# A change to a kernel

A Trainium2 kernel in raw Bass. Each change is traced through the code before it is run; then its result is given, and at the end why.

## The inputs

From the reference program:

~~~python
kernel_name = 'mk_flamingo_gated_d1_seqx_r8_4a3276'
~~~

The reference program's inputs, by name, type and shape:

~~~text
x: float32 [8, 128, 256]
ctx_2048: float32 [8, 128, 256]
g_xattn: float32 [1]
g_ffn: float32 [1]
L0_xattn_wq: float32 [256, 256]
L0_xattn_bq: float32 [256]
L0_xattn_wkv: float32 [512, 256]
L0_xattn_bkv: float32 [512]
L0_xattn_wp: float32 [256, 256]
L0_xattn_bp: float32 [256]
L0_ffn_gate_weight: float32 [64, 256]
L0_ffn_Wg: float32 [64, 176, 256]
L0_ffn_Wu: float32 [64, 176, 256]
L0_ffn_Wd: float32 [64, 256, 176]
L0_ffn_Sg: float32 [352, 256]
L0_ffn_Su: float32 [352, 256]
L0_ffn_Sd: float32 [256, 352]
~~~

## The kernel

This version passes the check below. Parts that the changes do not touch are left out, as marked.

~~~python
import concourse.bass as bass
from concourse import mybir
from contextlib import ExitStack
import numpy as np
P = 128
TILES, TOK, D = 8, 128, 256
T = TILES * TOK
HALF = T // 2
KC = D // P
HEADS, DH = 16, 16
VW = 32
ROWG = 4
HPC = HEADS // KC
EXPERTS, GROUPS, TOPG, TOPK = 64, 8, 3, 6
GSIZE = EXPERTS // GROUPS
CAP = 96
M = 176
MR = M - P
WG = 2 * M
ODD_AT = 64
MAINW = KC * WG + D
MS = 352
SCH = [(0, 128), (128, 128), (256, 96)]
ROW = D + EXPERTS
ROWS = T + 2 * P
RANK = 16
SUMMED = 4
LASTROW = TOPK * T + EXPERTS * CAP
PARTS = LASTROW + EXPERTS
LOGIT_BANK = (7, 6)
SD_BANK = (4, 5, 6, 3)
SD_ORDER = (1, 0, 3, 2)
NORM2 = ((0, 4), (4, 7), (7, 8))
H_BANK = (0, 1, 4, 5)
V_BANK = (4, 6, 7, 4)
UNIT_BUF = 4
ST_BANK = 2
Y_BANK = (7,) * (TILES - 2) + (5, 5)
RING = 8
PAIRS = RING // 2
GBUF = 8
OBUF = 8
BEHIND = 3
EPS = 1e-5
ROUND = 12582912.0
LOWEST = -87.33
MARK, CHOSEN = 1.0, 2.0
SCALE = 1.0 / float(np.sqrt(DH))
def gated_block(nc, a, out):
    f32, bf16, u32 = mybir.dt.float32, mybir.dt.bfloat16, mybir.dt.uint32
    ALU, ACT, AX = mybir.AluOpType, mybir.ActivationFunctionType, mybir.AxisListType
    ctx = ExitStack()
    with ctx:
        def sb(name, shape, dt=f32):
            return ctx.enter_context(nc.sbuf_tensor(name, shape, dt))
        def sem(name):
            return ctx.enter_context(nc.semaphore(name))
        def dram(name, shape, dt=f32):
            return nc.dram_tensor(name, shape, dt, kind="Internal").ap()
        table = dram("table", (ROWS, ROW))
        parts = dram("parts", (PARTS, D))
        def carver(arena):
            at = [0]
            def cut(n, parts=P):
                at[0] += n
                return arena[0:parts, at[0] - n:at[0]]
            return cut
        stream = sb("stream", [P, 20 * T])
        cut = carver(stream)
# ... lines 70 to 73 left out
        cut = carver(stream)
        wmain, wrem = [], []
        for _ in range(2):
# ... lines 77 to 79 left out
        wdn = [w[:, KC * WG:] for w in wmain]
        cut = carver(stream)
        ranked = [cut(TOPK * D) for _ in range(TILES)]
        scratch = sb("scratch", [P, 10880])
        cut = carver(scratch)
        xqT = cut(KC * T).rearrange("p (k t) -> p k t", k=KC)
        w_rows, w_fix = [cut(4 * D).rearrange("p (c h) -> p c h", c=4) for _ in range(2)]
# ... lines 87 to 89 left out
        cut = carver(scratch)
# ... lines 91 to 93 left out
        lists = cut(2 * EXPERTS, CAP)
        first, once = [cut(CAP, CAP) for _ in range(2)]
        slots = cut(EXPERTS, CAP)
        cut(T - 3 * EXPERTS - 2 * CAP)
        overT = cut(T, EXPERTS)
        logit, pexp, over = [cut(TILES * EXPERTS).rearrange("p (b e) -> p b e", b=TILES) for _ in range(3)]
        eout = cut(TILES * (EXPERTS + 8 - TOPK)).rearrange("p (b e) -> p b e", b=TILES)
        sup = [cut(512) for _ in range(2)]
        cut = carver(scratch)
        orow = [cut(D, CAP) for _ in range(OBUF)]
        gxT = [cut(KC * CAP).rearrange("p (k t) -> p k t", k=KC) for _ in range(2)]
        silu, hid = [[cut(M, CAP) for _ in range(2)] for _ in range(2)]
        hidT = [cut(CAP) for _ in range(4)]
        hidR = [cut(CAP, ODD_AT + MR) for _ in range(2)]
        lastrow = cut(D, EXPERTS)
        cut = carver(scratch[:, 7 * T:])
        gx = [cut(ROW, CAP) for _ in range(GBUF)]
        x = sb("x", [P, TILES, D])
        xn = sb("xn", [P, TILES, D])
        xq = sb("xq", [P, TILES, D])
        ctxT = sb("ctxT", [P, KC, T])
        hT = ctxT
        wp_int = sb("wp_int", [P, 2, D], bf16)
        wqT = sb("wqT", [P, KC, D])
# ... lines 118 to 121 left out
        tg = sb("tg", [P, 2])
# ... lines 123 to 128 left out
        ident = sb("ident", [P, P])
        identb = sb("identb", [P, P], bf16)
        before = sb("before", [P, P])
        beforeb = sb("beforeb", [P, P], bf16)
        lowerb = sb("lowerb", [P, P], bf16)
        onesb = sb("onesb", [P, P], bf16)
        onesf = sb("onesf", [P, P])
        slotc = sb("slotc", [P, 2 + 2 * EXPERTS + 2])
        rowbase, spare = slotc[:, 2:2 + EXPERTS], slotc[:, 2 + EXPERTS:2 + 2 * EXPERTS]
        parity = slotc[:, 2 + 2 * EXPERTS:]
        tokv = xn[:, 0:4].rearrange("p b h -> p (b h)").rearrange("p (i t) -> p i t", i=2)
        zeros = sb("zeros", [P, 2 * ROW])
        stat = sb("stat", [P, TILES, 6])
        mv = sb("mv", [P, TILES, 2])
        veps = sb("veps", [P, TILES])
# ... lines 144 to 156 left out
        wscale = sb("wscale", [P, D])
        oq = sb("oq", [P, TILES, D], bf16)
        oT = [sb(f"oT{i}", [P, KC, P], bf16) for i in range(2)]
        rows = sb("rows", [P, TILES, ROW])
        gateT = sb("gateT", [P, KC, EXPERTS])
        lmax = sb("lmax", [P, TILES])
        total = sb("total", [P, TILES])
        rtotal = sb("rtotal", [P, TILES])
# ... lines 165 to 172 left out
        sel = sb("sel", [P, TILES, EXPERTS], bf16)
        selS = sb("selS", [P, HALF], bf16)
        last = sb("last", [P, 4])
# ... lines 176 to 179 left out
        sidx = sb("sidx", [CAP, EXPERTS], u32)
        sgu = sb("sgu", [P, KC, 2, MS])
        sdn = sb("sdn", [P, 3, D])
        gw = [sb(f"gw{i}", [CAP, 1]) for i in range(4)]
        psum = ctx.enter_context(nc.psum_tensor("psum", [P, 8, 512], f32))
        bank = [psum[:, i] for i in range(8)]
        got_x, got_x2, got_w, got_w2, got_ctx, got_ctx2, got_kv, got_small, got_const, got_gate, got_tokv, got_shared, got_reverse = [
# ... lines 187 to 195 left out
        got_ranked = [sem(f"got_ranked{b}") for b in range(TILES)]
# ... lines 197 to 211 left out
            sem(n) for n in ("oT_psum", "oT_done", "y_psum", "y1_done", "x2_done")]
        h_done, hT_psum, hT_done, logit_psum, shift_done, pexp_done = [
            sem(n) for n in ("h_done", "hT_psum", "hT_done", "logit_psum", "shift_done", "pexp_done")]
        wrow_done, sel_done, selT_psum, key_done, pos_psum, over_done, overT_psum, overT_done = [
            sem(n) for n in ("wrow_done", "sel_done", "selT_psum", "key_done", "pos_psum", "over_done",
                             "overT_psum", "overT_done")]
        selS_done, rank_psum, key_made = sem("selS_done"), sem("rank_psum"), sem("key_made")
        slotc_done, lists_done, lists_psum = sem("slotc_done"), sem("lists_done"), sem("lists_psum")
        order_done, slot_psum, idx_done = sem("order_done"), sem("slot_psum"), sem("idx_done")
        sup_done = sem("sup_done")
        sg_psum, sgate_done, sact_done, sd_psum, base_done = [
            sem(n) for n in ("sg_psum", "sgate_done", "sact_done", "sd_psum", "base_done")]
        gT_psum, gxT_done, up_psum, silu_done, hid_done, hidT_psum, hidT_done, down_psum, gw_done, orow_done, sidx_done = [
            sem(n) for n in ("gT_psum", "gxT_done", "up_psum", "silu_done", "hid_done", "hidT_psum", "hidT_done", "down_psum",
                             "gw_done", "orow_done", "sidx_done")]
        hidR_done = sem("hidR_done")
        corr_psum, sum_done, y_done = [sem(n) for n in ("corr_psum", "sum_done", "y_done")]
        FIRST, LAPS = PAIRS + 1, EXPERTS // RING - 2
        def main_slot(e):
            return e if e < RING else RING + e % RING
        def rem_slot(j):
            return j if j < PAIRS else PAIRS + j % PAIRS
# ... lines 234 to 237 left out
        def _(sp):
            sp.dma_start(x[:, 0:4], a["x"][:, 0:4]).then_inc(got_x, 16)
            sp.dma_start(x[:, 4:8], a["x"][:, 4:8]).then_inc(got_x2, 16)
            sp.dma_start(w_rows[:, 0:2], a["w_rows"][:, 0:2]).then_inc(got_w, 16)
            sp.dma_start(wkv[:, :, 0:D], a["wkv"][:, :, 0:D]).then_inc(got_kv, 16)
            sp.dma_start(ctxT[:, :, 0:512], a["ctxT"][:, :, 0:512]).then_inc(got_ctx, 16)
            sp.dma_start(ctxT[:, :, 512:T], a["ctxT"][:, :, 512:T]).then_inc(got_ctx2, 16)
            sp.dma_start(w_rows[:, 2:4], a["w_rows"][:, 2:4]).then_inc(got_w2, 16)
            sp.dma_start(wkv[:, :, D:2 * D], a["wkv"][:, :, D:2 * D]).then_inc(got_w2, 16)
            sp.dma_start(gateT[:], a["gateT"]).then_inc(got_gate, 16)
            sp.dma_start(reverse[:], a["reverse"]).then_inc(got_reverse, 16)
            sp.wait_ge(pool_set, 1)
            sp.dma_start(table[T:ROWS].rearrange("(p a) h -> p (a h)", p=P), zeros[:]).then_inc(table_out, 16)
            sp.dma_start(sgu[:], a["sgu"]).then_inc(got_shared, 16)
            sp.dma_start(sdn[:, 0:2], a["sdn"][0:2 * P].rearrange("(c p) h -> p c h", p=P)).then_inc(got_shared, 16)
            sp.dma_start(sdn[0:SCH[2][1], 2], a["sdn"][2 * P:MS]).then_inc(got_shared, 16)
            def load(e, r):
                sp.dma_start(wmain[r], a["wmain"][e]).then_inc(got_main[r], 16)
            def load_rem(j, r):
                sp.dma_start(wrem[r], a["wrem"][j]).then_inc(got_rem[r], 16)
            for e in range(RING):
                load(e, e)
                if e % 2:
                    load_rem(e // 2, e // 2)
            sp.dma_start(parts[0:TOPK * T].rearrange("(p a b) h -> p a (b h)", p=P, b=2),
                         zeros[:, 0:2 * D].unsqueeze(1).broadcast_to([P, TOPK * T // P // 2, 2 * D])).then_inc(parts_zero, 16)
            sp.wait_ge(oq_done, TILES)
            sp.dma_start(tokv, a["tokv"]).then_inc(got_tokv, 16)
            sp.wait_ge(pv_psum, TILES)
            for e in range(RING, 2 * RING):
                load(e, e)
                if e % 2:
                    load_rem(e // 2, e // 2)
            for b in range(0, TILES, 2):
                sp.wait_ge(wrow_done, 1 + b // 4)
                for n in (b, b + 1):
                    sp.dma_start(table[P * n:P * n + P], rows[:, n]).then_inc(table_out, 16)
            with sp.Fori(0, LAPS) as lap:
                for r in range(RING):
                    if r % 2 == 0:
                        sp.wait_ge(down_psum, lap * PAIRS + (PAIRS + r // 2 + 1))
                        sp.nop(nofuse=True)
                    e = bass.ds(lap * RING + (2 * RING + r), 1)
                    load_from = a["wmain"][e].squeeze(0)
                    sp.dma_start(wmain[RING + r], load_from).then_inc(got_main[RING + r], 16)
                    if r % 2:
                        j = bass.ds(lap * PAIRS + (2 * PAIRS + r // 2), 1)
                        sp.dma_start(wrem[PAIRS + r // 2], a["wrem"][j].squeeze(0)).then_inc(got_rem[PAIRS + r // 2], 16)
            for i in range(OBUF):
                sp.wait_ge(out_done[i], 16 * (EXPERTS // OBUF))
            sp.dma_start(lastrow, parts[LASTROW:LASTROW + EXPERTS]).then_inc(got_last, 16)
            for b in range(TILES):
                sp.dma_start(ranked[b], parts[TOPK * TOK * b:TOPK * TOK * (b + 1)].rearrange("(p k) h -> p (k h)", k=TOPK)).then_inc(got_ranked[b], 16)
            for b in range(TILES):
                sp.wait_ge(y_done, b + 1)
                sp.dma_start(out[b], xn[:, b]).then_inc(stored, 16)
            sp.wait_ge(stored, 16 * TILES)
        @block.gpsimd
        def _(pool):
# ... lines 297 to 323 left out
            def residual(m):
                pool.wait_ge(y1_done, m + 1)
                g.tensor_tensor(x[:, m], xq[:, m], x[:, m], ALU.add).then_inc(x2_done, 1)
# ... lines 327 to 357 left out
            pool.wait_ge(got_tokv, 16)
            pool.wait_ge(selS_done, 1)
            g.tensor_tensor(key2, selS[:], tokv[:, 1], ALU.mult).then_inc(key_done, 1)
            for u in range(3, 6):
                shared_hidden(u)
            def gather(e):
                g.indirect_dma_start(gx[e % GBUF], None, table, bass.IndirectOffsetOnAxis(gidx[:, e:e + 1], 0)).then_inc(got_rows[e % GBUF], 16)
            def scatter(e):
                pool.wait_ge(orow_done, e + 1)
                g.indirect_dma_start(parts, bass.IndirectOffsetOnAxis(sidx[:, e:e + 1], 0), orow[e % OBUF], None).then_inc(out_done[e % OBUF], 16)
            pool.wait_ge(table_out, 16 * (TILES + 1))
            pool.wait_ge(idx_done, 1)
            pool.wait_ge(sact_done, 6)
            for e in range(GBUF):
                gather(e)
            pool.wait_ge(parts_zero, 16)
            pool.wait_ge(sidx_done, 1)
            for e in range(EXPERTS + BEHIND):
                if e + GBUF < EXPERTS:
                    pool.wait_ge(gw_done, e + 1)
                    gather(e + GBUF)
                if e >= BEHIND:
                    scatter(e - BEHIND)
        @block.scalar
        def _(act):
            s = nc.scalar
            act.dma_start(bqk[:], a["bqk"]).then_inc(got_small, 16)
            act.dma_start(gates[:], a["gates"].broadcast_to([P, 2])).then_inc(got_small, 16)
            for i, t in enumerate((ident, before)):
                act.dma_start(t[:], a["consts"][:, P * i:P * i + P]).then_inc(got_const, 16)
            act.dma_start(slotc[:], a["consts"][:, 2 * P:]).then_inc(got_const, 16)
            for i in range(2):
                act.dma_start(bvp[:, i], a["bvp"][i:i + 1].broadcast_to([P, D])).then_inc(got_small, 16)
# ... lines 391 to 398 left out
            def normalise(b):
                s.activation(xn[:, b], x[:, b], ACT.Identity, bias=nmr[:, b:b + 1], scale=rstd[:, b:b + 1]).then_inc(xn_done, 1)
# ... lines 401 to 439 left out
            def second_norm(b):
                s.activation(rows[:, b, 0:D], x[:, b], ACT.Identity, bias=nmr[:, b:b + 1], scale=rstd[:, b:b + 1]).then_inc(h_done, 1)
# ... lines 442 to 444 left out
            def silu_gate(u):
                act.wait_ge(sg_psum, u + 1)
                if u >= 2:
                    act.wait_ge(sact_done, u - 1)
                n = SCH[u % 3][1]
                s.activation(sgate[u % 2][0:n], bank[2 * (u % 2)][0:n], ACT.Silu).then_inc(sgate_done, 1)
                s.activation(sup[u % 2][0:n], bank[2 * (u % 2) + 1][0:n], ACT.Copy).then_inc(sup_done, 1)
# ... lines 452 to 493 left out
            silu_gate(1)
            act.wait_ge(selT_psum, 1)
            s.activation(selS[:], bank[4][:, 0:HALF // 2].bitcast(bf16), ACT.Copy).then_inc(selS_done, 1)
            silu_gate(2)
            silu_gate(3)
            silu_gate(4)
            for j in range(2):
                act.wait_ge(overT_psum, j + 1)
                s.activation(overT[:, 512 * j:512 * j + 512], bank[7][0:EXPERTS], ACT.Copy).then_inc(overT_done, 1)
            silu_gate(5)
            def silu_of(e, r):
                act.wait_ge(up_psum, e + 1)
                s.activation(silu[r % 2], bank[2 + r % 2][0:CAP, 0:M], ACT.Silu).then_inc(silu_done, 1)
            def remainder(e, r):
                rows_at = ODD_AT * (r % 2)
                act.wait_ge(hidT_psum, e + 1)
                s.activation(hidR[r // 2 % 2][rows_at:rows_at + MR], bank[7][rows_at:rows_at + MR, CAP * (r % 2):CAP * (r % 2) + CAP], ACT.Copy).then_inc(hidR_done, 1)
            def rows_out(j, q, free):
                act.wait_ge(down_psum, j + 1)
                for i in range(2):
                    if free:
                        act.wait_ge(out_done[(2 * q + i) % OBUF], 16 * ((2 * q + i) // OBUF))
                    s.activation(orow[(2 * q + i) % OBUF], bank[4 + i][0:CAP, 0:D], ACT.Copy).then_inc(orow_done, 1)
            def pair(j, q, free):
                silu_of(j * 2, 2 * q)
                if q:
                    remainder(j * 2 - 1, 2 * q - 1)
                silu_of(j * 2 + 1, 2 * q + 1)
                remainder(j * 2, 2 * q)
                if q:
                    rows_out(j - 1, q - 1, free)
# ... lines 525 to 527 left out
                pair(j, j, True)
            remainder(EXPERTS - 1, EXPERTS - 1)
            rows_out(EXPERTS // 2 - 1, EXPERTS // 2 - 1, True)
        @block.vector
        def _(dve):
            v = nc.vector
            chain = [0]
            def link(ins):
                chain[0] += 1
                ins.then_inc(dve_chain, 1)
                dve.wait_ge(dve_chain, chain[0])
# ... lines 539 to 543 left out
            def stats(b, done):
                v.bn_stats(stat[:, b], x[:, b]).then_inc(done, 1)
# ... lines 546 to 632 left out
            STEPS = 3
# ... lines 634 to 651 left out
            def project(m):
                dve.wait_ge(y_psum, m + 1)
                v.scalar_tensor_tensor(out=xq_flat[:, bass.ds(m * D, D)], in0=bank[Y_BANK[m]][:, 0:D], scalar=osc[:, bass.ds(m, 1)],
                                       in1=wscale[:], op0=ALU.mult, op1=ALU.mult).then_inc(y1_done, 1)
# ... lines 656 to 665 left out
            def norm2_nmr(i):
                n = slice(*NORM2[i])
                dve.wait_ge(rstd_done, 2 + i)
                v.scalar_tensor_tensor(out=nmr[:, n], in0=mv[:, n, 0], scalar=-1.0, in1=rstd[:, n], op0=ALU.mult, op1=ALU.mult).then_inc(nmr_done, 1)
            def four(half):
                return slice(4 * half, 4 * half + 4)
            def shift_logits(half):
                n = four(half)
                from_bank = bank[LOGIT_BANK[half]][:].rearrange("p (b e) -> p b e", b=TILES)[:, n]
                dve.wait_ge(logit_psum, 2 * half + 2)
                link(v.tensor_reduce(lmax[:, n], from_bank, AX.X, ALU.max))
                link(v.tensor_tensor(logit[:, n], from_bank, lmax[:, n].unsqueeze(2).broadcast_to([P, 4, EXPERTS]), ALU.subtract))
                v.tensor_scalar(logit[:, n], logit[:, n], LOWEST, None, ALU.max).then_inc(shift_done, 1)
            def best_groups(half):
                n = four(half)
                dve.wait_ge(shift_done, half + 1)
                link(v.tensor_reduce(gbest[:, n, 0:GROUPS], logit[:, n].rearrange("p b (g e) -> p b g e", g=GROUPS), AX.X, ALU.max))
                for b in range(4 * half, 4 * half + 4):
                    i = v.max(g8[:, b], gbest[:, b, 0:GROUPS])
                link(i)
                link(v.tensor_copy(gtop[:, n, 0:TOPG], g8[:, n, 0:TOPG]))
            def candidates(half):
                n = four(half)
                for b in range(4 * half, 4 * half + 4):
                    i = v.match_replace(gout[:, b], gtop[:, b], gbest[:, b], CHOSEN)
                link(i)
                link(v.tensor_scalar(gcap[:, n], gout[:, n, 0:GROUPS], CHOSEN, LOWEST, ALU.is_lt, ALU.mult))
                link(v.tensor_tensor(cand[:, n, 0:EXPERTS].rearrange("p b (g e) -> p b g e", g=GROUPS), logit[:, n].rearrange("p b (g e) -> p b g e", g=GROUPS),
                                     gcap[:, n].unsqueeze(3).broadcast_to([P, 4, GROUPS, GSIZE]), ALU.min))
            def best_experts(half):
                n = four(half)
                for b in range(4 * half, 4 * half + 4):
                    i = v.max(e8[:, b], cand[:, b, 0:EXPERTS])
                link(i)
                link(v.tensor_copy(etop[:, n, 0:TOPK], e8[:, n, 0:TOPK]))
                for b in range(4 * half, 4 * half + 4):
                    i = v.match_replace(eout[:, b], etop[:, b], cand[:, b], CHOSEN)
                link(i)
                v.tensor_scalar(sel[:, n], eout[:, n, 0:EXPERTS], CHOSEN, None, ALU.is_equal).then_inc(sel_done, 1)
            def weights(half):
                n = four(half)
                dve.wait_ge(pexp_done, 4 * half + 4)
                link(v.reciprocal(rtotal[:, n], total[:, n]))
                link(v.tensor_scalar(rtotal[:, n], rtotal[:, n], tg[:, 1:2], None, ALU.mult))
                link(v.tensor_tensor(pexp[:, n], pexp[:, n], rtotal[:, n].unsqueeze(2).broadcast_to([P, 4, EXPERTS]), ALU.mult))
                v.scalar_tensor_tensor(out=rows[:, n, D:ROW], in0=eout[:, n, 0:EXPERTS], scalar=CHOSEN, in1=pexp[:, n],
                                       op0=ALU.is_equal, op1=ALU.mult).then_inc(wrow_done, 1)
            def attend(b):
                if b >= 3:
                    project(b - 3)
                if b >= 4:
                    stats2(b - 4)
                if b == TILES - 1:
                    norm2_veps(0)
                if b + 2 < TILES:
                    maximum(b + 2, 1)
                if b >= 1:
                    heads_normalised(b - 1, (b - 1) % 2)
                if b + 2 < TILES:
                    maximum(b + 2, 0)
                    split_max(b + 2)
                if b >= 1:
                    heads_scale(b - 1)
                    heads_rscale(b - 1)
                if b == TILES - 1:
                    norm2_nmr(0)
# ... lines 732 to 761 left out
            norm2_nmr(2)
            candidates(0)
            best_experts(0)
            weights(0)
            shift_logits(1)
            best_groups(1)
            candidates(1)
            best_experts(1)
            weights(1)
            pos_bank = bank[6][:].rearrange("p (b e) -> p b e", b=TILES)
            dve.wait_ge(rank_psum, 1)
            dve.wait_ge(selS_done, 1)
            v.tensor_tensor(key, bank[5], selS[:], ALU.mult).then_inc(key_made, 1)
            dve.wait_ge(key_made, 1)
            def round_(r):
                link(v.max(order[:, 8 * r:8 * r + 8], key))
                if 8 * r + 8 < CAP:
                    link(v.match_replace(key, order[:, 8 * r:8 * r + 8], key, 0.0))
            def add_shared(j):
                dve.wait_ge(sd_psum, SD_ORDER.index(j) + 1)
                for b in (2 * j, 2 * j + 1):
                    v.scalar_tensor_tensor(out=x[:, b], in0=bank[SD_BANK[j]][:, D * (b % 2):D * (b % 2) + D], scalar=tg[:, 1:2],
                                           in1=x[:, b], op0=ALU.mult, op1=ALU.add).then_inc(base_done, 1)
            round_(0)
            dve.wait_ge(pos_psum, 1)
            dve.wait_ge(wrow_done, 2)
            v.scalar_tensor_tensor(out=over, in0=pos_bank, scalar=CAP - 1.0, in1=rows[:, :, D:ROW], op0=ALU.is_ge, op1=ALU.mult).then_inc(over_done, 1)
            for r in range(1, CAP // 8):
                round_(r)
                if r == 4:
                    dve.wait_ge(key_done, 1)
                    link(v.tensor_reduce(last[:, 0:1], key2, AX.X, ALU.max))
                    link(v.tensor_scalar(last[:, 1:2], last[:, 0:1], -float(RANK), RANK * (T + 1.0), ALU.mult, ALU.add))
# ... lines 795 to 802 left out
            link(v.tensor_tensor(slots, slots, empty[:], ALU.add))
            v.tensor_scalar(gidx[:], slots, -1.0 / RANK, T + 0.4, ALU.mult, ALU.add).then_inc(idx_done, 1)
            link(v.scalar_tensor_tensor(out=empty[:], in0=slots, scalar=0.0, in1=spare[0:CAP], op0=ALU.is_equal, op1=ALU.mult))
            dve.wait_ge(idx_done, 1)
            link(v.scalar_tensor_tensor(out=slots, in0=gidx[:], scalar=float(RANK + TOPK), in1=slots, op0=ALU.mult, op1=ALU.add))
            link(v.scalar_tensor_tensor(out=slots, in0=slots, scalar=slotc[0:CAP, 0:1], in1=rowbase[0:CAP], op0=ALU.mult, op1=ALU.add))
            v.tensor_tensor(sidx[:], slots, empty[:], ALU.add).then_inc(sidx_done, 1)
            for j in SD_ORDER[:3]:
                add_shared(j)
            def rows_across(e, r):
                dve.wait_ge(gT_psum, e + 1)
                v.tensor_copy(gxT[r % 2], bank[r % 2][:, 0:KC * CAP].rearrange("p (k t) -> p k t", k=KC)).then_inc(gxT_done, 1)
            def token_weights(e, r):
                v.tensor_scalar(gw[r % 4][:], gx[r % GBUF][:, bass.ds(e + D, 1)], slotc[0:CAP, 0:1], slotc[0:CAP, 1:2], ALU.mult, ALU.add).then_inc(gw_done, 1)
            def hidden(e, r):
                dve.wait_ge(silu_done, e + 1)
                dve.wait_ge(gw_done, e + 1)
                v.scalar_tensor_tensor(out=hid[r % 2], in0=silu[r % 2], scalar=gw[r % 4][:], in1=bank[2 + r % 2][0:CAP, M:2 * M],
                                       op0=ALU.mult, op1=ALU.mult).then_inc(hid_done, 1)
            def hidden_across(e, r):
                dve.wait_ge(hidT_psum, e + 1)
                v.tensor_copy(hidT[r % 4], bank[6][:, 0:CAP]).then_inc(hidT_done, 1)
            def pair(j, q, more):
                if q:
                    hidden_across(j * 2 - 1, 2 * q - 1)
                if more:
                    rows_across(j * 2 + 2, 2 * q + 2)
                hidden(j * 2, 2 * q)
                if more:
                    token_weights(j * 2 + 2, 2 * q + 2)
                hidden_across(j * 2, 2 * q)
                if more:
                    rows_across(j * 2 + 3, 2 * q + 3)
                hidden(j * 2 + 1, 2 * q + 1)
                if more:
                    token_weights(j * 2 + 3, 2 * q + 3)
            rows_across(0, 0)
            token_weights(0, 0)
            add_shared(SD_ORDER[3])
            rows_across(1, 1)
            token_weights(1, 1)
            for j in range(FIRST):
                pair(j, j, True)
            for j in range(FIRST, EXPERTS // 2):
                pair(j, j, j + 1 < EXPERTS // 2)
            hidden_across(EXPERTS - 1, EXPERTS - 1)
            for b in range(TILES):
                dve.wait_ge(got_ranked[b], 16)
                v.tensor_reduce(xn[:, b], ranked[b][:, 0:SUMMED * D].rearrange("p (k h) -> p h k", k=SUMMED), AX.X, ALU.add).then_inc(sum_done, 1)
                dve.wait_ge(sum_done, b + 1)
                dve.wait_ge(corr_psum, b + 1)
                v.tensor_tensor(xn[:, b], xn[:, b], bank[b][:, 0:D], ALU.add).then_inc(y_done, 1)
        @block.tensor
        def _(pe):
            t = nc.tensor
# ... lines 858 to 975 left out
            def project(m):
                pe.wait_ge(oT_done, m + 1)
                for k in range(KC):
                    last = t.matmul(bank[Y_BANK[m]][:, 0:D], oT[m % 2][:, k], wpT[:, k], start=(k == 0), stop=(k == KC - 1))
                last.then_inc(y_psum, 1)
            def attend(b):
                scores_t(b)
                if b + 1 < TILES:
                    negmax_across(b + 1)
                if b >= 3:
                    pe.wait_ge(norm_done, b - 1)
                    project(b - 3)
                if b >= 1:
                    heads_times_values(b - 1)
                if b + 2 < TILES:
                    scores(b + 2)
                if b >= 1:
                    heads_across(b - 1)
                if b >= 2:
                    heads_row(b - 2)
# ... lines 996 to 1020 left out
            def shared_up(u, which=(0, 1)):
                h, c = u // 3, u % 3
                m0, n = SCH[c]
                if u >= 2:
                    pe.wait_ge(sup_done, u - 1)
                for i in which:
                    for k in range(KC):
                        last = t.matmul(bank[2 * (u % 2) + i][0:n], sgu[:, k, i, m0:m0 + n], hT[:, k, 512 * h:512 * h + 512], start=(k == 0), stop=(k == KC - 1))
                if 1 in which:
                    last.then_inc(sg_psum, 1)
# ... lines 1031 to 1056 left out
            t.matmul(bank[5][:], ident[:], tokv[:, 0], start=True, stop=False)
            pe.wait_ge(sel_done, 2)
            selT = bank[4][:, 0:HALF // 2].bitcast(bf16)
            for b in range(TILES):
                half = b // 4
                last = t.transpose(selT[EXPERTS * half:EXPERTS * (half + 1), P * (b % 4):P * (b % 4) + P], sel[:, b], identb[:])
            last.then_inc(selT_psum, 1)
            for b in range(TILES):
                dst = bank[6][:, EXPERTS * b:EXPERTS * b + EXPERTS]
                for c in range(b):
                    t.matmul(dst, onesb[:], sel[:, c], start=(c == 0), stop=False)
                last = t.matmul(dst, beforeb[:], sel[:, b], start=(b == 0), stop=True)
            last.then_inc(pos_psum, 1)
            pe.wait_ge(selS_done, 1)
            pe.wait_ge(pool_set, 12)
            t.matmul(bank[5][:], lowerb[:], selS[:], start=False, stop=True).then_inc(rank_psum, 1)
            def shared_down(j):
                for b in (2 * j, 2 * j + 1):
                    for c, (m0, n) in enumerate(SCH):
                        last = t.matmul(bank[SD_BANK[j]][:, D * (b % 2):D * (b % 2) + D], sact[0:n, c * T + P * b:c * T + P * b + P], sdn[0:n, c], start=(c == 0), stop=(c == 2))
                last.then_inc(sd_psum, 1)
            shared_up(2, (1,))
            shared_up(3)
            shared_up(4)
            pe.wait_ge(over_done, 1)
            for j in range(2):
                if j:
                    pe.wait_ge(sact_done, 3)
                    pe.wait_ge(key_made, 1)
                    shared_down(1)
                    pe.wait_ge(overT_done, j)
                for b in range(4):
                    last = t.transpose(bank[7][0:EXPERTS, P * b:P * b + P], over[:, 4 * j + b], ident[:])
                last.then_inc(overT_psum, 1)
            shared_up(5)
            shared_down(0)
            pe.wait_ge(order_done, 1)
            pe.wait_ge(overT_done, 2)
            t.transpose(bank[7][0:CAP, 0:2 * EXPERTS], order[:], ident[:]).then_inc(lists_psum, 1)
            pe.wait_ge(lists_done, 1)
            pe.wait_ge(slotc_done, 2)
# ... lines 1098 to 1107 left out
            def rows_across(e, r, times):
                pe.wait_ge(got_rows[r % GBUF], times * 16 + 16 * (r // GBUF + 1))
                for k in range(KC):
                    last = t.transpose(bank[r % 2][:, CAP * k:CAP * k + CAP], gx[r % GBUF][:, P * k:P * k + P], ident[0:CAP, 0:CAP])
                last.then_inc(gT_psum, 1)
# ... lines 1113 to 1119 left out
            def hidden_across(e, r):
                rows_at = ODD_AT * (r % 2)
                pe.wait_ge(hid_done, e + 1)
                if r:
                    pe.wait_ge(hidT_done, e)
                    pe.wait_ge(hidR_done, e)
                t.transpose(bank[6][:, 0:CAP], hid[r % 2][:, 0:P], ident[0:CAP, 0:CAP])
                t.transpose(bank[7][0:rows_at + MR, CAP * (r % 2):CAP * (r % 2) + CAP], hid[r % 2][:, P - rows_at:M], ident[0:CAP, 0:CAP]).then_inc(hidT_psum, 1)
            def down(j, q, times):
                slot = rem_slot(q)
                pe.wait_ge(got_rem[slot], 16 if q < PAIRS else times * 16 + 16 * (q // PAIRS))
                pe.wait_ge(hidT_done, j * 2 + 2)
                pe.wait_ge(hidR_done, j * 2 + 2)
                if q:
                    pe.wait_ge(orow_done, j * 2)
                for i in range(2):
                    t.matmul(bank[4 + i][0:CAP, 0:D], hidT[(2 * q + i) % 4], wdn[main_slot(2 * q + i)], start=True, stop=False)
                for i in range(2):
                    rows_at = slice(ODD_AT * i, ODD_AT * i + MR)
                    last = t.matmul(bank[4 + i][0:CAP, 0:D], hidR[q % 2][rows_at], wrem[slot][rows_at], start=False, stop=True)
                last.then_inc(down_psum, 1)
            def pair(j, q, times, more):
                up(j * 2, 2 * q, times)
                if q:
                    hidden_across(j * 2 - 1, 2 * q - 1)
                if more:
                    rows_across(j * 2 + 2, 2 * q + 2, times)
                up(j * 2 + 1, 2 * q + 1, times)
                hidden_across(j * 2, 2 * q)
                if more:
                    rows_across(j * 2 + 3, 2 * q + 3, times)
                if q:
                    down(j - 1, q - 1, times)
# ... lines 1153 to 1158 left out
                pair(j, j, 0, j + 1 < EXPERTS // 2)
            hidden_across(EXPERTS - 1, EXPERTS - 1)
            down(EXPERTS // 2 - 1, EXPERTS // 2 - 1, 0)
            pe.wait_ge(orow_done, EXPERTS)
            pe.wait_ge(got_last, 16)
            for b in range(TILES):
                t.matmul(bank[b][:, 0:D], overT[:, P * b:P * b + P], lastrow, start=True, stop=False)
                t.matmul(bank[b][:, 0:D], ident[:], x[:, b], start=False, stop=False)
            for b in range(TILES):
                pe.wait_ge(got_ranked[b], 16)
                for k in range(SUMMED, TOPK):
                    last = t.matmul(bank[b][:, 0:D], ident[:], ranked[b][:, D * k:D * k + D], start=False, stop=(k == TOPK - 1))
                last.then_inc(corr_psum, 1)
def constants():
    slot = np.arange(P)
    notlast = np.where(slot == CAP - 1, 0.0, 1.0)
    rowbase = np.full((P, EXPERTS), -float(RANK * T))
    rowbase[CAP - 1] = LASTROW + np.arange(EXPERTS)
    spare = slot[:, None] + CAP * np.arange(EXPERTS)[None] + 0.0
    spare[CAP - 1:] = 0.0
    odd = (slot // DH % 2).astype(np.float64)
    c = np.concatenate([np.eye(P), np.triu(np.ones((P, P)), 1), notlast[:, None], 1 - notlast[:, None], rowbase, spare, 1 - odd[:, None], odd[:, None]], 1)
    tok = np.arange(T).reshape(2, 1, HALF)
    tokv = np.repeat(np.stack([RANK * (T - tok), tok + 1], 2), EXPERTS, 1).reshape(P, 2, HALF)
    reverse = np.zeros((CAP, CAP))
    reverse[:CAP - 1, :CAP - 1] = np.eye(CAP - 1)[::-1]
    return c.astype(np.float32), tokv.astype(np.float32), reverse.astype(np.float32)
def kernel(**inputs):
# ... lines 1187 to 1216 left out
    a = {k: nc.dram_tensor(k + "_in", t.shape, mybir.dt.from_np(t.dtype), kind="ExternalInput").ap() for k, t in arrays.items()}
    out = nc.dram_tensor("out", (TILES, TOK, D), mybir.dt.float32, kind="ExternalOutput").ap()
# ... lines 1219 to 1222 left out
~~~

## The check

Each version is built for the chip and then run in the instruction-level simulator with its race detector on. The run must end, and the outputs must be finite and agree with the reference within bounds. A version can fail by a data race, a semaphore race, a deadlock, NaN or inf, wrong values, a read of memory that it has not written, or a refusal by the build. The simulator fills memory that was never written with NaN and refuses most reads of bytes that still belong to an earlier tile. The race detector takes semaphore waits and drains, with what follows from them, as order. Queue order serves between TensorE's matmuls and transposes, except in the row-tile case below; on another engine it does not order a compute instruction's write after an earlier compute instruction's read, whatever the distance. It also counts as data races, when nothing orders them, two engines on one PSUM bank and 32-partition quadrant, reads included; two matmuls from different row tiles of one tiling mode into one bank and quadrant; and two Pool instructions in which different Q7 cores both read or both write the same 16 partitions, the cores being counted from each operand's start partition. A wait on an engine's compute instruction covers its earlier compute instructions. Most reads of SBUF or PSUM bytes last written under another tensor's name are refused, padding included.

## Change 1, to the kernel above

~~~diff
--- before.py
+++ after.py
@@ -21,10 +21,10 @@
 MAINW = KC * WG + D
 MS = 352
 SCH = [(0, 128), (128, 128), (256, 96)]
-ROW = D + EXPERTS
 ROWS = T + 2 * P
 RANK = 16
 SUMMED = 4
+Y_BANKS = 4
 LASTROW = TOPK * T + EXPERTS * CAP
 PARTS = LASTROW + EXPERTS
 LOGIT_BANK = (7, 6)
@@ -57,7 +57,7 @@
             return ctx.enter_context(nc.semaphore(name))
         def dram(name, shape, dt=f32):
             return nc.dram_tensor(name, shape, dt, kind="Internal").ap()
-        table = dram("table", (ROWS, ROW))
+        table = dram("table", (ROWS, D))
         parts = dram("parts", (PARTS, D))
         def carver(arena):
             at = [0]
@@ -80,6 +80,9 @@
         wdn = [w[:, KC * WG:] for w in wmain]
         cut = carver(stream)
         ranked = [cut(TOPK * D) for _ in range(TILES)]
+        overT = cut(T, EXPERTS)
+        over = cut(TILES * EXPERTS).rearrange("p (b e) -> p b e", b=TILES)
+        one_rank = cut(TILES * EXPERTS).rearrange("p (b e) -> p b e", b=TILES)
         scratch = sb("scratch", [P, 10880])
         cut = carver(scratch)
         xqT = cut(KC * T).rearrange("p (k t) -> p k t", k=KC)
@@ -94,11 +97,11 @@
         lists = cut(2 * EXPERTS, CAP)
         first, once = [cut(CAP, CAP) for _ in range(2)]
         slots = cut(EXPERTS, CAP)
-        cut(T - 3 * EXPERTS - 2 * CAP)
-        overT = cut(T, EXPERTS)
-        logit, pexp, over = [cut(TILES * EXPERTS).rearrange("p (b e) -> p b e", b=TILES) for _ in range(3)]
+        logit, pexp = [cut(TILES * EXPERTS).rearrange("p (b e) -> p b e", b=TILES) for _ in range(2)]
         eout = cut(TILES * (EXPERTS + 8 - TOPK)).rearrange("p (b e) -> p b e", b=TILES)
         sup = [cut(512) for _ in range(2)]
+        gx = [cut(D, CAP) for _ in range(GBUF)]
+        rankS = cut(TILES * EXPERTS).rearrange("p (b e) -> p b e", b=TILES)
         cut = carver(scratch)
         orow = [cut(D, CAP) for _ in range(OBUF)]
         gxT = [cut(KC * CAP).rearrange("p (k t) -> p k t", k=KC) for _ in range(2)]
@@ -106,8 +109,6 @@
         hidT = [cut(CAP) for _ in range(4)]
         hidR = [cut(CAP, ODD_AT + MR) for _ in range(2)]
         lastrow = cut(D, EXPERTS)
-        cut = carver(scratch[:, 7 * T:])
-        gx = [cut(ROW, CAP) for _ in range(GBUF)]
         x = sb("x", [P, TILES, D])
         xn = sb("xn", [P, TILES, D])
         xq = sb("xq", [P, TILES, D])
@@ -137,7 +138,7 @@
         rowbase, spare = slotc[:, 2:2 + EXPERTS], slotc[:, 2 + EXPERTS:2 + 2 * EXPERTS]
         parity = slotc[:, 2 + 2 * EXPERTS:]
         tokv = xn[:, 0:4].rearrange("p b h -> p (b h)").rearrange("p (i t) -> p i t", i=2)
-        zeros = sb("zeros", [P, 2 * ROW])
+        zeros = sb("zeros", [P, 2 * D])
         stat = sb("stat", [P, TILES, 6])
         mv = sb("mv", [P, TILES, 2])
         veps = sb("veps", [P, TILES])
@@ -157,7 +158,7 @@
         wscale = sb("wscale", [P, D])
         oq = sb("oq", [P, TILES, D], bf16)
         oT = [sb(f"oT{i}", [P, KC, P], bf16) for i in range(2)]
-        rows = sb("rows", [P, TILES, ROW])
+        rows = sb("rows", [P, TILES, D])
         gateT = sb("gateT", [P, KC, EXPERTS])
         lmax = sb("lmax", [P, TILES])
         total = sb("total", [P, TILES])
@@ -180,7 +181,7 @@
         sidx = sb("sidx", [CAP, EXPERTS], u32)
         sgu = sb("sgu", [P, KC, 2, MS])
         sdn = sb("sdn", [P, 3, D])
-        gw = [sb(f"gw{i}", [CAP, 1]) for i in range(4)]
+        wrank = sb("wrank", [P, TOPK, TILES])
         psum = ctx.enter_context(nc.psum_tensor("psum", [P, 8, 512], f32))
         bank = [psum[:, i] for i in range(8)]
         got_x, got_x2, got_w, got_w2, got_ctx, got_ctx2, got_kv, got_small, got_const, got_gate, got_tokv, got_shared, got_reverse = [
@@ -212,18 +213,18 @@
             sem(n) for n in ("oT_psum", "oT_done", "y_psum", "y1_done", "x2_done")]
         h_done, hT_psum, hT_done, logit_psum, shift_done, pexp_done = [
             sem(n) for n in ("h_done", "hT_psum", "hT_done", "logit_psum", "shift_done", "pexp_done")]
-        wrow_done, sel_done, selT_psum, key_done, pos_psum, over_done, overT_psum, overT_done = [
-            sem(n) for n in ("wrow_done", "sel_done", "selT_psum", "key_done", "pos_psum", "over_done",
+        weight_done, sel_done, selT_psum, key_done, pos_psum, over_done, overT_psum, overT_done = [
+            sem(n) for n in ("weight_done", "sel_done", "selT_psum", "key_done", "pos_psum", "over_done",
                              "overT_psum", "overT_done")]
-        selS_done, rank_psum, key_made = sem("selS_done"), sem("rank_psum"), sem("key_made")
+        selS_done, rank_psum, rankS_done, key_made = sem("selS_done"), sem("rank_psum"), sem("rankS_done"), sem("key_made")
         slotc_done, lists_done, lists_psum = sem("slotc_done"), sem("lists_done"), sem("lists_psum")
         order_done, slot_psum, idx_done = sem("order_done"), sem("slot_psum"), sem("idx_done")
         sup_done = sem("sup_done")
         sg_psum, sgate_done, sact_done, sd_psum, base_done = [
             sem(n) for n in ("sg_psum", "sgate_done", "sact_done", "sd_psum", "base_done")]
-        gT_psum, gxT_done, up_psum, silu_done, hid_done, hidT_psum, hidT_done, down_psum, gw_done, orow_done, sidx_done = [
+        gT_psum, gxT_done, up_psum, silu_done, hid_done, hidT_psum, hidT_done, down_psum, scaled_done, orow_done, sidx_done = [
             sem(n) for n in ("gT_psum", "gxT_done", "up_psum", "silu_done", "hid_done", "hidT_psum", "hidT_done", "down_psum",
-                             "gw_done", "orow_done", "sidx_done")]
+                             "scaled_done", "orow_done", "sidx_done")]
         hidR_done = sem("hidR_done")
         corr_psum, sum_done, y_done = [sem(n) for n in ("corr_psum", "sum_done", "y_done")]
         FIRST, LAPS = PAIRS + 1, EXPERTS // RING - 2
@@ -269,7 +270,7 @@
                 if e % 2:
                     load_rem(e // 2, e // 2)
             for b in range(0, TILES, 2):
-                sp.wait_ge(wrow_done, 1 + b // 4)
+                sp.wait_ge(h_done, b + 2)
                 for n in (b, b + 1):
                     sp.dma_start(table[P * n:P * n + P], rows[:, n]).then_inc(table_out, 16)
             with sp.Fori(0, LAPS) as lap:
@@ -367,14 +368,13 @@
                 g.indirect_dma_start(parts, bass.IndirectOffsetOnAxis(sidx[:, e:e + 1], 0), orow[e % OBUF], None).then_inc(out_done[e % OBUF], 16)
             pool.wait_ge(table_out, 16 * (TILES + 1))
             pool.wait_ge(idx_done, 1)
-            pool.wait_ge(sact_done, 6)
             for e in range(GBUF):
                 gather(e)
             pool.wait_ge(parts_zero, 16)
             pool.wait_ge(sidx_done, 1)
             for e in range(EXPERTS + BEHIND):
                 if e + GBUF < EXPERTS:
-                    pool.wait_ge(gw_done, e + 1)
+                    pool.wait_ge(gT_psum, e + 1)
                     gather(e + GBUF)
                 if e >= BEHIND:
                     scatter(e - BEHIND)
@@ -496,10 +496,9 @@
             s.activation(selS[:], bank[4][:, 0:HALF // 2].bitcast(bf16), ACT.Copy).then_inc(selS_done, 1)
             silu_gate(2)
             silu_gate(3)
+            act.wait_ge(rank_psum, 2)
+            s.activation(rankS, bank[6].rearrange("p (b e) -> p b e", b=TILES), ACT.Copy).then_inc(rankS_done, 1)
             silu_gate(4)
-            for j in range(2):
-                act.wait_ge(overT_psum, j + 1)
-                s.activation(overT[:, 512 * j:512 * j + 512], bank[7][0:EXPERTS], ACT.Copy).then_inc(overT_done, 1)
             silu_gate(5)
             def silu_of(e, r):
                 act.wait_ge(up_psum, e + 1)
@@ -528,6 +527,15 @@
                 pair(j, j, True)
             remainder(EXPERTS - 1, EXPERTS - 1)
             rows_out(EXPERTS // 2 - 1, EXPERTS // 2 - 1, True)
+            act.wait_ge(overT_psum, 1)
+            for j in range(2):
+                s.activation(overT[:, 512 * j:512 * j + 512], bank[4 + j][0:EXPERTS], ACT.Copy).then_inc(overT_done, 1)
+            act.wait_ge(weight_done, TOPK)
+            for b in range(TILES):
+                act.wait_ge(got_ranked[b], 16)
+                for k in range(SUMMED, TOPK):
+                    part = ranked[b][:, D * k:D * k + D]
+                    s.activation(part, part, ACT.Copy, scale=wrank[:, k, b:b + 1]).then_inc(scaled_done, 1)
         @block.vector
         def _(dve):
             v = nc.vector
@@ -702,14 +710,22 @@
                     i = v.match_replace(eout[:, b], etop[:, b], cand[:, b], CHOSEN)
                 link(i)
                 v.tensor_scalar(sel[:, n], eout[:, n, 0:EXPERTS], CHOSEN, None, ALU.is_equal).then_inc(sel_done, 1)
-            def weights(half):
-                n = four(half)
-                dve.wait_ge(pexp_done, 4 * half + 4)
-                link(v.reciprocal(rtotal[:, n], total[:, n]))
-                link(v.tensor_scalar(rtotal[:, n], rtotal[:, n], tg[:, 1:2], None, ALU.mult))
-                link(v.tensor_tensor(pexp[:, n], pexp[:, n], rtotal[:, n].unsqueeze(2).broadcast_to([P, 4, EXPERTS]), ALU.mult))
-                v.scalar_tensor_tensor(out=rows[:, n, D:ROW], in0=eout[:, n, 0:EXPERTS], scalar=CHOSEN, in1=pexp[:, n],
-                                       op0=ALU.is_equal, op1=ALU.mult).then_inc(wrow_done, 1)
+            def weight_step(i):
+                if i == 0:
+                    dve.wait_ge(pexp_done, TILES)
+                    link(v.reciprocal(rtotal[:], total[:]))
+                    link(v.tensor_scalar(rtotal[:], rtotal[:], tg[:, 1:2], None, ALU.mult))
+                elif i == 1:
+                    link(v.tensor_tensor(pexp, pexp, rtotal[:].unsqueeze(2).broadcast_to([P, TILES, EXPERTS]), ALU.mult))
+                elif i == 2:
+                    link(v.scalar_tensor_tensor(out=pexp, in0=eout[:, :, 0:EXPERTS], scalar=CHOSEN, in1=pexp, op0=ALU.is_equal, op1=ALU.mult))
+                    dve.wait_ge(rankS_done, 1)
+                elif i % 2:
+                    link(v.scalar_tensor_tensor(out=one_rank, in0=rankS, scalar=float((i - 3) // 2), in1=pexp, op0=ALU.is_equal, op1=ALU.mult))
+                else:
+                    v.tensor_reduce(wrank[:, (i - 4) // 2], one_rank, AX.X, ALU.add).then_inc(weight_done, 1)
+                    dve.wait_ge(weight_done, (i - 4) // 2 + 1)
+            WEIGHT_STEPS = 3 + 2 * TOPK
             def attend(b):
                 if b >= 3:
                     project(b - 3)
@@ -762,13 +778,10 @@
             norm2_nmr(2)
             candidates(0)
             best_experts(0)
-            weights(0)
             shift_logits(1)
             best_groups(1)
             candidates(1)
             best_experts(1)
-            weights(1)
-            pos_bank = bank[6][:].rearrange("p (b e) -> p b e", b=TILES)
             dve.wait_ge(rank_psum, 1)
             dve.wait_ge(selS_done, 1)
             v.tensor_tensor(key, bank[5], selS[:], ALU.mult).then_inc(key_made, 1)
@@ -782,11 +795,7 @@
                 for b in (2 * j, 2 * j + 1):
                     v.scalar_tensor_tensor(out=x[:, b], in0=bank[SD_BANK[j]][:, D * (b % 2):D * (b % 2) + D], scalar=tg[:, 1:2],
                                            in1=x[:, b], op0=ALU.mult, op1=ALU.add).then_inc(base_done, 1)
-            round_(0)
-            dve.wait_ge(pos_psum, 1)
-            dve.wait_ge(wrow_done, 2)
-            v.scalar_tensor_tensor(out=over, in0=pos_bank, scalar=CAP - 1.0, in1=rows[:, :, D:ROW], op0=ALU.is_ge, op1=ALU.mult).then_inc(over_done, 1)
-            for r in range(1, CAP // 8):
+            for r in range(CAP // 8):
                 round_(r)
                 if r == 4:
                     dve.wait_ge(key_done, 1)
@@ -812,13 +821,9 @@
             def rows_across(e, r):
                 dve.wait_ge(gT_psum, e + 1)
                 v.tensor_copy(gxT[r % 2], bank[r % 2][:, 0:KC * CAP].rearrange("p (k t) -> p k t", k=KC)).then_inc(gxT_done, 1)
-            def token_weights(e, r):
-                v.tensor_scalar(gw[r % 4][:], gx[r % GBUF][:, bass.ds(e + D, 1)], slotc[0:CAP, 0:1], slotc[0:CAP, 1:2], ALU.mult, ALU.add).then_inc(gw_done, 1)
             def hidden(e, r):
                 dve.wait_ge(silu_done, e + 1)
-                dve.wait_ge(gw_done, e + 1)
-                v.scalar_tensor_tensor(out=hid[r % 2], in0=silu[r % 2], scalar=gw[r % 4][:], in1=bank[2 + r % 2][0:CAP, M:2 * M],
-                                       op0=ALU.mult, op1=ALU.mult).then_inc(hid_done, 1)
+                v.tensor_tensor(hid[r % 2], silu[r % 2], bank[2 + r % 2][0:CAP, M:2 * M], ALU.mult).then_inc(hid_done, 1)
             def hidden_across(e, r):
                 dve.wait_ge(hidT_psum, e + 1)
                 v.tensor_copy(hidT[r % 4], bank[6][:, 0:CAP]).then_inc(hidT_done, 1)
@@ -828,30 +833,30 @@
                 if more:
                     rows_across(j * 2 + 2, 2 * q + 2)
                 hidden(j * 2, 2 * q)
-                if more:
-                    token_weights(j * 2 + 2, 2 * q + 2)
                 hidden_across(j * 2, 2 * q)
                 if more:
                     rows_across(j * 2 + 3, 2 * q + 3)
                 hidden(j * 2 + 1, 2 * q + 1)
-                if more:
-                    token_weights(j * 2 + 3, 2 * q + 3)
             rows_across(0, 0)
-            token_weights(0, 0)
             add_shared(SD_ORDER[3])
             rows_across(1, 1)
-            token_weights(1, 1)
             for j in range(FIRST):
                 pair(j, j, True)
             for j in range(FIRST, EXPERTS // 2):
                 pair(j, j, j + 1 < EXPERTS // 2)
+                if j < FIRST + WEIGHT_STEPS:
+                    weight_step(j - FIRST)
             hidden_across(EXPERTS - 1, EXPERTS - 1)
+            dve.wait_ge(pos_psum, 1)
+            v.scalar_tensor_tensor(out=over, in0=bank[6].rearrange("p (b e) -> p b e", b=TILES), scalar=CAP - 1.0, in1=pexp, op0=ALU.is_ge, op1=ALU.mult).then_inc(over_done, 1)
             for b in range(TILES):
                 dve.wait_ge(got_ranked[b], 16)
-                v.tensor_reduce(xn[:, b], ranked[b][:, 0:SUMMED * D].rearrange("p (k h) -> p h k", k=SUMMED), AX.X, ALU.add).then_inc(sum_done, 1)
-                dve.wait_ge(sum_done, b + 1)
+                for k in range(SUMMED):
+                    v.scalar_tensor_tensor(out=xn[:, b], in0=ranked[b][:, D * k:D * k + D], scalar=wrank[:, k, b:b + 1], in1=xn[:, b] if k else x[:, b],
+                                           op0=ALU.mult, op1=ALU.add).then_inc(sum_done, 1)
+                    dve.wait_ge(sum_done, SUMMED * b + k + 1)
                 dve.wait_ge(corr_psum, b + 1)
-                v.tensor_tensor(xn[:, b], xn[:, b], bank[b][:, 0:D], ALU.add).then_inc(y_done, 1)
+                v.tensor_tensor(xn[:, b], xn[:, b], bank[b % Y_BANKS][:, D * (b // Y_BANKS):D * (b // Y_BANKS) + D], ALU.add).then_inc(y_done, 1)
         @block.tensor
         def _(pe):
             t = nc.tensor
@@ -1061,15 +1066,13 @@
                 half = b // 4
                 last = t.transpose(selT[EXPERTS * half:EXPERTS * (half + 1), P * (b % 4):P * (b % 4) + P], sel[:, b], identb[:])
             last.then_inc(selT_psum, 1)
-            for b in range(TILES):
-                dst = bank[6][:, EXPERTS * b:EXPERTS * b + EXPERTS]
-                for c in range(b):
-                    t.matmul(dst, onesb[:], sel[:, c], start=(c == 0), stop=False)
-                last = t.matmul(dst, beforeb[:], sel[:, b], start=(b == 0), stop=True)
-            last.then_inc(pos_psum, 1)
             pe.wait_ge(selS_done, 1)
             pe.wait_ge(pool_set, 12)
             t.matmul(bank[5][:], lowerb[:], selS[:], start=False, stop=True).then_inc(rank_psum, 1)
+            for b in range(TILES):
+                half = slice(EXPERTS * (b // 4), EXPERTS * (b // 4 + 1))
+                last = t.matmul(bank[6][:, EXPERTS * b:EXPERTS * b + EXPERTS], selS[half, P * (b % 4):P * (b % 4) + P], lowerb[half, half], start=True, stop=True)
+            last.then_inc(rank_psum, 1)
             def shared_down(j):
                 for b in (2 * j, 2 * j + 1):
                     for c, (m0, n) in enumerate(SCH):
@@ -1078,20 +1081,12 @@
             shared_up(2, (1,))
             shared_up(3)
             shared_up(4)
-            pe.wait_ge(over_done, 1)
-            for j in range(2):
-                if j:
-                    pe.wait_ge(sact_done, 3)
-                    pe.wait_ge(key_made, 1)
-                    shared_down(1)
-                    pe.wait_ge(overT_done, j)
-                for b in range(4):
-                    last = t.transpose(bank[7][0:EXPERTS, P * b:P * b + P], over[:, 4 * j + b], ident[:])
-                last.then_inc(overT_psum, 1)
+            pe.wait_ge(sact_done, 3)
+            pe.wait_ge(key_made, 1)
+            shared_down(1)
             shared_up(5)
             shared_down(0)
             pe.wait_ge(order_done, 1)
-            pe.wait_ge(overT_done, 2)
             t.transpose(bank[7][0:CAP, 0:2 * EXPERTS], order[:], ident[:]).then_inc(lists_psum, 1)
             pe.wait_ge(lists_done, 1)
             pe.wait_ge(slotc_done, 2)
@@ -1159,15 +1154,27 @@
                 pair(j, j, 0, j + 1 < EXPERTS // 2)
             hidden_across(EXPERTS - 1, EXPERTS - 1)
             down(EXPERTS // 2 - 1, EXPERTS // 2 - 1, 0)
+            for b in range(TILES):
+                dst = bank[6][:, EXPERTS * b:EXPERTS * b + EXPERTS]
+                for c in range(b):
+                    t.matmul(dst, onesb[:], sel[:, c], start=(c == 0), stop=False)
+                last = t.matmul(dst, beforeb[:], sel[:, b], start=(b == 0), stop=True)
+            last.then_inc(pos_psum, 1)
             pe.wait_ge(orow_done, EXPERTS)
+            pe.wait_ge(over_done, 1)
+            for b in range(TILES):
+                last = t.transpose(bank[4 + b // 4][0:EXPERTS, P * (b % 4):P * (b % 4) + P], over[:, b], ident[:])
+            last.then_inc(overT_psum, 1)
             pe.wait_ge(got_last, 16)
+            pe.wait_ge(overT_done, 2)
             for b in range(TILES):
-                t.matmul(bank[b][:, 0:D], overT[:, P * b:P * b + P], lastrow, start=True, stop=False)
-                t.matmul(bank[b][:, 0:D], ident[:], x[:, b], start=False, stop=False)
-            for b in range(TILES):
-                pe.wait_ge(got_ranked[b], 16)
+                if b >= Y_BANKS:
+                    pe.wait_ge(y_done, b - Y_BANKS + 1)
+                dst = bank[b % Y_BANKS][:, D * (b // Y_BANKS):D * (b // Y_BANKS) + D]
+                t.matmul(dst, overT[:, P * b:P * b + P], lastrow, start=True, stop=False)
+                pe.wait_ge(scaled_done, (TOPK - SUMMED) * (b + 1))
                 for k in range(SUMMED, TOPK):
-                    last = t.matmul(bank[b][:, 0:D], ident[:], ranked[b][:, D * k:D * k + D], start=False, stop=(k == TOPK - 1))
+                    last = t.matmul(dst, ident[:], ranked[b][:, D * k:D * k + D], start=False, stop=(k == TOPK - 1))
                 last.then_inc(corr_psum, 1)
 def constants():
     slot = np.arange(P)
~~~

### Trace

1. Hunks in order.
   - Constants: `ROW` goes and `Y_BANKS = 4` comes.
   - `table` and `rows` shrink to D columns, and `zeros` to 2*D.
   - `overT`, `over` and the new `one_rank` are cut from `stream` after `ranked`.
   - In `scratch` the filler cut goes. `gx` (width D) follows `sup`, then new `rankS`.
   - `gw` becomes `wrank`. Semaphores become `weight_done`, `rankS_done` and `scaled_done`.
   - SP waits `h_done` before the table stores.
   - Pool drops `sact_done >= 6` and replaces `gw_done` by `gT_psum`.
   - ACT copies bank 6 to `rankS`. `overT` copies move to the tail, and scaling of `ranked` is added.
   - DVE turns `weights` into `weight_step`, and `over` moves to the tail. `hidden` loses its weight, and the sums are weighted.
   - PE makes per-block rank matmuls into bank 6 from `selS` halves. The pos matmuls and `over` transposes move to the tail, and the final sums use banks 0..3.

2. Table width. `table[T:ROWS]` has 256 rows of 256, so `(p a) h -> p (a h)` gives [128, 512], which equals `zeros` at 2*D. The stores take `rows[:, n]`, [128, 256]. Does `h_done >= b + 2` cover them? `second_norm(b)` increments once per block and is the printed writer of that region, with ACT in order, so it covers them. `table_out` still totals 16*9, which is `16 * (TILES + 1)`.

3. Scratch. The old filler makes `lists`, `first`, `once`, `slots` and the filler total T. Call the hidden cuts before them H. From there the new sizes are 384 + 1024 (`logit`, `pexp`) + 528 (`eout`) + 1024 (`sup`) + 2048 (`gx`) + 512 (`rankS`) = 5520. The total is H + 5520, against 10880. The old `gx` at 7T had to miss `overT`, so H + 2048 <= 7168 and H <= 5120. The end is therefore at most 10640, which fits.

4. Does the expert carve overwrite `pexp` or `eout` before the weight steps? It takes orow 2048, gxT 384, silu and hid 704, hidT 384, hidR 192 and lastrow 256, which is 3968. `pexp` starts at H + 896. The hidden cuts hold at least `sact` with 3T = 3072 columns, so that is 3968 or more. No overlap appears. `gx` also no longer shares bytes with `sact`, so the removed `sact_done` wait guarded nothing still there.

5. Gather reuse. `gather(e + GBUF)` overwrites `gx[e % 8]`. Its remaining printed reader is the PE transpose in `rows_across`, whose last instruction increments `gT_psum`. The wait `gT_psum >= e + 1` covers it, since DVE no longer reads `gx`.

6. The new rank matmuls on PE. `t.matmul(bank[6][:, 64*b:64*b+64], selS[half, ...], lowerb[half, half], start=True, stop=True)`.
   - For b = 0..3, `half` is 0:64, so lhsT is [64, 128] bf16 on partitions 0..63.
   - For b = 4..7, `half` is 64:128, so lhsT is [64, 128] on partitions 64..127.
   - Both operands start on the same partition and the dtypes agree, so the operands are legal.
   - K = 64 and M = 128: the output covers all four quadrants of bank 6, columns 0..255 for the first four and 256..511 for the others.

7. Is anything between b = 3 and b = 4? The loop has no wait, and the semaphore is incremented only by `last.then_inc(rank_psum, 1)` after b = 7. So the b = 3 matmul runs from row tile 0 and the b = 4 matmul from row tile 64, in the same 64-row mode, into one bank and the same quadrants. The Trainium skill's PSUM page says row tiles of one mode may not access a bank at the same time and that software must synchronise them. It measured a collision error or silently wrong sums when two such writes met. Disjoint columns do not help, because the conflict goes by bank and quadrant. Queue order does not serve across row tiles. No wait closes this, so it is a data race on every schedule.

8. Comparison with `down`: it also uses row slices 0 and 64 of `hidR`, but these go to bank 4 for i = 0 and bank 5 for i = 1. The next pair's matmuls there come after `orow_done`. That pattern separates the row tiles by bank; the new loop does not.

9. `rankS`. ACT waits `rank_psum >= 2`, which follows all eight matmuls, then copies bank 6. DVE's `rank_psum >= 1` covers bank 5 only, and it reads only bank 5. The consumer waits `rankS_done >= 1` at step 2.

10. Stream placement. `ranked` fills 0..12287 (8*1536), `overT` 12288..13311, `over` 13312..13823, and `one_rank` 13824..14335. The weights need 2 * (8*960 + 4*256) = 17408 of 20480 columns. Lines 77 to 79 are left out, so the exact cuts are not shown. With back-to-back cuts, the second set starts at 8704 and slot 13 is 13504..14463, which contains `one_rank`.

11. Is slot 13 free when `one_rank` is written? `weight_step(3)` runs after DVE pair 8, and the steps continue to 14 at pair 19. `main_slot(21)` is 13 and `main_slot(29)` is 13, and SP refills it until expert 61. At pair 8 DVE has waited for `silu_done` of expert 17, not for any use of expert 21. SP may issue the load of 21 after `down_psum >= 7`. Nothing orders the DVE write with that DMA. A second race therefore follows under that layout, with damaged weights too. It comes later than step 7 and depends on unseen lines. A spacer in the 3072 spare columns would move the second set, but a whole set of 8704 cannot start after 14336.

12. `over` and `overT` are written only after the last `down`: `over` after `pos_psum`, and `overT` after `overT_psum`. They lie outside `ranked`, so the final loads do not touch them.

13. Tail banks. The pos matmuls write bank 6 after the last `down`, whose wait `hidT_done >= 64` covers DVE's reads of bank 6. The `over` transposes write banks 4 and 5 after `orow_done >= 64`. Then blocks 4..7 reuse banks 0..3 at columns 256..511 after `y_done >= b - 3`, so PE and DVE do not meet there. The group at columns 0..255 is already finished when start clears the bits.

14. Tail counts. `scaled_done >= 2*(b+1)` matches two scalings per block. `sum_done` reaches 4*b+k+1, which matches its waits. `weight_done` ends at 6, and ACT waits for 6. DVE's reads of `wrank` follow its own waits. `y_done` for block 0 needs only `corr_psum >= 1`, so there is no cycle.

15. Ranking. The bank 6 conflict between the b = 3 and b = 4 matmuls is fully printed, occurs before the experts start, and has no wait between its sides. The `one_rank` overlap is a probable second race. The forecast is a data race reported at the new rank matmuls.

Verdict before the run: it fails with a data race (chance of passing: 4 in 100).

### Result

The version failed with a data race.

~~~text
PsumBankConflict: PSUM bank conflict (core 0): PE WRITE(psum) and the earlier PE WRITE(psum) both use PSUM bank 6, partitions 0-31, and nothing orders them: the earlier instruction is PE instruction #633 and engine PE is only synchronized with PE instructions through #628. PSUM collision: two Tensor Engine matmuls from different row tiles (stationary operands at SBUF partitions 0 and 64, tiling mode 64x128) write the same PSUM bank quadrant (partitions 0-127 and 0-127) without ordering. The PE array runs different row tiles of one tiling mode concurrently; on trn2 this is NRT error 1004 (PSUM_COLLISION) at 4 or more fp32 columns per matmul and silently wrong sums at 1-2 columns.
Prior Instruction I-3333 :  PE Matmult out=[dt.float32@psum_set+3264:[[4096, 128], [1, 64]]] in=[dt.bfloat16@lowerb_set:[[128, 64], [1, 64]], dt.bfloat16@selS_set+384:[[512, 64], [1, 128]]] start_tensor_calc=True stop_tensor_calc=True tile_size=(64, 128) tile_position=(0, 0) 
Current Instruction I-3334 :  PE Matmult out=[dt.float32@psum_set+3328:[[4096, 128], [1, 64]]] in=[dt.bfloat16@lowerb_set+8256:[[128, 64], [1, 64]], dt.bfloat16@selS_set+32768:[[512, 64], [1, 128]]] start_tensor_calc=True stop_tensor_calc=True tile_size=(64, 128) tile_position=(64, 0) 
~~~

## Trying a fix

Step 7 found it: I-3333 is b = 3 on row tile 0, I-3334 is b = 4 on row tile 64, both writing bank 6. A counted wait must separate them. Step 11's likely `one_rank` overlap is mended too, by moving it to `stream[:, 0:512]`, first-set space used once.

~~~diff
--- before.py
+++ after.py
@@ -83,5 +83,5 @@
         overT = cut(T, EXPERTS)
         over = cut(TILES * EXPERTS).rearrange("p (b e) -> p b e", b=TILES)
-        one_rank = cut(TILES * EXPERTS).rearrange("p (b e) -> p b e", b=TILES)
+        one_rank = stream[:, 0:TILES * EXPERTS].rearrange("p (b e) -> p b e", b=TILES)
         scratch = sb("scratch", [P, 10880])
         cut = carver(scratch)
@@ -497,5 +497,5 @@
             silu_gate(2)
             silu_gate(3)
-            act.wait_ge(rank_psum, 2)
+            act.wait_ge(rank_psum, 3)
             s.activation(rankS, bank[6].rearrange("p (b e) -> p b e", b=TILES), ACT.Copy).then_inc(rankS_done, 1)
             silu_gate(4)
@@ -1073,4 +1073,7 @@
                 half = slice(EXPERTS * (b // 4), EXPERTS * (b // 4 + 1))
                 last = t.matmul(bank[6][:, EXPERTS * b:EXPERTS * b + EXPERTS], selS[half, P * (b % 4):P * (b % 4) + P], lowerb[half, half], start=True, stop=True)
+                if b == 3:
+                    last.then_inc(rank_psum, 1)
+                    pe.wait_ge(rank_psum, 2)
             last.then_inc(rank_psum, 1)
             def shared_down(j):
~~~

`rank_psum` now reaches 1 at bank 5, 2 at b = 3 and 3 at b = 7, so PE passes its wait before the second row tile and ACT copies all eight blocks. `one_rank` is first written after expert 17's `silu_done`, hence after PE's uses of experts 0..7, and is finished before `ranked` loads. The remaining risk is the left-out lines: an unseen `rank_psum` wait, or another use of the `scratch` bytes now holding `gx` and `rankS`. Chance of passing: 82 in 100.

The patched version passed the check.

The run confirms that the counted wait closes the bank 6 conflict; the patched version was not run on a chip. The patch cures the fault and gives up only the overlap of the `b` = 3 and `b` = 4 matmuls. The `one_rank` hunk was not tested alone, so it is not proven; "first-set space used once" rests on left-out carve lines.

## Why change 1 failed

The deciding rule is in the check, the message and the Trainium skill's PSUM page alike: row tiles of one mode may not write one bank and quadrant unordered, and TensorE queue order does not serve there. Before the change, the position matmuls that stood here wrote bank 6 from all 128 partitions of `sel`, `onesb` and `beforeb`.

A chip would be harmed: that page measured error 1004 at 4 or more fp32 columns, and each write here has 64.

The trace in hindsight. The forecast was right. Step 7 decided it.

One sentence of step 4 is false where it says "`gx` also no longer shares bytes with `sact`". By steps 3 and 4, H lies in 3072..5120, so `sact` ended below the old `gx` at 7168. The old `sup`, at H + 4112 to H + 5136, did overlap `gx` (7168..9728). The removal still holds, because `gx` is now cut after `sup`.

Steps 4, 10 and 11 rest on left-out carve lines. The second race of step 11 was never shown by a run. It is likely real, since with back-to-back cuts inside a set `one_rank` at 13824..14335 falls inside the second weight set wherever that set starts in its room of 8704..11776. The patched version moves `one_rank` to the first 512 columns of `stream`, which that set does not reach.

To carry over. When matmuls take their operands from only part of the partitions, check whether two of them, from different row tiles of one tiling mode, write the same PSUM bank and quadrant with nothing, such as a semaphore wait, that orders one after the other. Disjoint columns and TensorE queue order do not protect them.
